# A change to a kernel

A Trainium2 kernel in raw Bass. Each change is traced through the code before it is run; then its result is given, and at the end why.

## The inputs

The reference program's inputs, by name, type and shape:

~~~text
x: float32 [32, 112, 256]
ctx_768: float32 [32, 375, 192]
L0_xattn_Wq: float32 [256, 512]
L0_xattn_Wk: float32 [192, 512]
L0_xattn_Wv: float32 [192, 512]
L0_xattn_Wout: float32 [512, 256]
L0_xattn_bout: float32 [256]
L0_ffn_Wr: float32 [256, 8]
L0_ffn_rb: float32 [8]
L0_ffn_W1: float32 [8, 256, 512]
L0_ffn_W2: float32 [8, 512, 256]
L0_ffn_W3: float32 [8, 256, 512]
L0_ffn_Ws1: float32 [256, 512]
L0_ffn_Ws2: float32 [512, 256]
L0_ffn_Ws3: float32 [256, 512]
~~~

## The kernel

This version passes the check below. Parts that the changes do not touch are left out, as marked.

~~~python
from contextlib import ExitStack
import concourse.bass as bass
from concourse import mybir
F32 = mybir.dt.float32
F32R = mybir.dt.float32r
U32 = mybir.dt.uint32
ALU = mybir.AluOpType
ACT = mybir.ActivationFunctionType
AX = mybir.AxisListType
EPS = 1e-5
def wait(eng, sem, count):
    if not isinstance(count, int) or count > 0:
        eng.wait_ge(sem, count)
# ... lines 14 to 38 left out
        before = among(PROLOGUE)
    else:
        before = among(PROLOGUE) - ("w" in kinds) + among(names_of(1, False)) * p
# ... lines 42 to 76 left out
def build(nc, x, ctx, Wq, Wk, Wv, Wout, bout, Wr, rb, W1, W2, W3, Ws1, Ws2, Ws3, out):
    B, N, D = x.shape
# ... lines 79 to 83 left out
    E, _, H = W1.shape
    TOKENS = B * N
# ... lines 86 to 88 left out
    PAIRS = B // 2
# ... lines 90 to 93 left out
    TILES = TOKENS // 128
    CHUNK = 512
    CHUNKS = TOKENS // CHUNK
    TC = CHUNK // 128
    MH = H // 128
    PIECES = 6
    DONE_TILES = 2
# ... lines 101 to 110 left out
    sem = lambda name: top.enter_context(nc.semaphore(name))
    with top:
        stage = sb("stage", [128, 4096])
        w_hi1 = sb("w_hi1", [128, PIECES * 512], F32R)
# ... lines 115 to 130 left out
        bank = [banks[i // 2][:, i % 2, :] for i in range(8)]
# ... lines 132 to 148 left out
def attention(nc, g):
    (x, ctx, Wq, Wk, Wv, Wout, bout, Ws1, Ws2, Ws3) = (g[k] for k in "x ctx Wq Wk Wv Wout bout Ws1 Ws2 Ws3".split())
    (N, D, M, ME, INNER, HEADS, DH, KR, KT, CT, PAIRS, N2, QSCALE) = (
        g[k] for k in "N D M ME INNER HEADS DH KR KT CT PAIRS N2 QSCALE".split())
    (stage, w_hi1, w_lo1, ident, bank, banks, weights_in, bout_in, x1, x1_stored, sw_hi, x1_dram, load_expert, shared_piece) = (
        g[k] for k in "stage w_hi1 w_lo1 ident bank banks weights_in bout_in x1 x1_stored sw_hi x1_dram load_expert shared_piece".split())
    (x1_first, xn2, stats2, mean_var2, var_eps2, rstd2, minus_half2, eps2, firstT_hi, firstT_lo, second_bias) = (
        g[k] for k in "x1_first xn2 stats2 mean_var2 var_eps2 rstd2 minus_half2 eps2 firstT_hi firstT_lo second_bias".split())
    (wr, rb_sb, wr_split, first_logits, router_in, W1, W2, W3, Wr, rb, PIECES, TC, CHUNK, E) = (
        g[k] for k in "wr rb_sb wr_split first_logits router_in W1 W2 W3 Wr rb PIECES TC CHUNK E".split())
    (wsplit, half_in, half_hi, half_lo, stage_free, HALVES, sw_ready) = (
        g[k] for k in "wsplit half_in half_hi half_lo stage_free HALVES sw_ready".split())
    outf, z_first, DONE_TILES, H, MH, x1_second, first_rows = (
# ... lines 162 to 165 left out
    sem = lambda name: own.enter_context(nc.semaphore(name))
    with own:
# ... lines 168 to 200 left out
        sil = [stage[:, 3072 + i * 512:3584 + i * 512] for i in range(2)]
        hid = [ctx_in[i][:].rearrange("p t c -> p (t c)")[:, 0:512] for i in range(2)]
        hT_hi, hT_lo = [[w[:, i, :].rearrange("p (m n) -> p m n", m=MH) for i in range(2)] for w in (wk_hi, wk_lo)]
# ... lines 204 to 271 left out
        def _(sp):
# ... lines 273 to 315 left out
            def body(p, two_more=True):
                first = isinstance(p, int) and p == 0
# ... lines 318 to 366 left out
        def _(pool):
# ... lines 368 to 386 left out
            def split_values(name, b, n_hi, n_v, at_v):
# ... lines 388 to 394 left out
                pool.tensor_tensor(v_both[b][:, t, :, 1, :], raw, v_both[b][:, t, :, 0, :].bitcast(F32),
                                   ALU.subtract).then_inc(v_ready, 1)
            def add_bout(i, n):
                pool.wait_ge(res_loaded[i], 16 * n)
                pool.tensor_tensor(x_res[i][:], x_res[i][:], bout_sb[:], ALU.add).then_inc(res_biased, 1)
            def split_piece(h, m):
# ... lines 401 to 403 left out
                pool.tensor_tensor(raw.bitcast(F32R), raw, hi.bitcast(F32), ALU.subtract).then_inc(half_lo, 1)
            def lo_of_weights(p, m):
# ... lines 406 to 408 left out
                for j in (2 * m, 2 * m + 1):
                    cols = slice(j * 512, (j + 1) * 512)
                    pool.wait_ge(sw_hi, j + 1)
                    pool.tensor_tensor(w_lo1[:, cols], shared_piece(j), w_hi1[:, cols].bitcast(F32),
                                       ALU.subtract).then_inc(sw_ready, 1)
# ... lines 414 to 422 left out
            def normalise(p, s):
                two = slice(2 * (s % 2), 2 * (s % 2) + 2)
                pool.wait_ge(inv_ready, 8 * p + s + 1)
                pool.tensor_tensor(probs[:, two, :], probs[:, two, :],
                                   inv_sum[:, 2 * s:2 * s + 2].rearrange("p (e o) -> p e o", o=1).to_broadcast([N, 2, M]),
                                   ALU.mult).then_inc(probs_ready, 1)
            def first_rstd_of():
                pool.wait_ge(norm_consts2, 2)
                pool.wait_ge(first_var, 1)
                pool.tensor_tensor(var_eps2[:], mean_var2[:, :, 1], eps2[:], ALU.add).then_inc(first_var_eps, 1)
                pool.wait_ge(first_var_eps, 1)
                pool.tensor_tensor(rstd2[:], var_eps2[:], minus_half2[:], ALU.pow).then_inc(first_rstd, 1)
            def second_rstd_of():
                pool.wait_ge(second_var, 1)
                pool.tensor_tensor(var_eps2[:], mean_var2[:, :, 1], eps2[:], ALU.add).then_inc(second_var_eps, 1)
# ... lines 438 to 443 left out
            def body(p):
                first = isinstance(p, int) and p == 0
# ... lines 446 to 492 left out
            pool.tensor_tensor(second_bias[:], mean_var2[:, :, 0], rstd2[:], ALU.mult).then_inc(second_product, 1)
            pool.wait_ge(second_product, 1)
            pool.tensor_scalar(second_bias[:], second_bias[:], -1.0, None, ALU.mult).then_inc(second_bias_ready, 1)
            pool.wait_ge(second_bias_ready, 1)
        @block.scalar
        def _(act):
# ... lines 499 to 505 left out
            def unit(n_made, name, b, ps, n_v=None, at_v=None):
                act.wait_ge(unit_made, n_made)
                if name[0] == "x":
                    act.activation(xT_hi[:], ps[:, 0:2 * N2].rearrange("p (k n) -> p k n", k=2),
                                   ACT.Copy).then_inc(unit_hi, 1)
                elif name[0] == "t":
                    act.activation(firstT_hi[:, int(name[1]), :], ps[:], ACT.Copy).then_inc(unit_hi, 1)
                elif name[0] == "q":
                    act.activation(q_hi[:, heads_of(name), :, :], ps_q(ps), ACT.Copy).then_inc(unit_hi, 1)
                elif name[0] == "k":
                    act.activation(k_hi[b][:, int(name[1]), :], ps[:, 0:ME], ACT.Copy).then_inc(unit_hi, 1)
                elif name[0] == "v":
                    wait(act, v_ready, n_v - 2)
                    act.activation(v_raw[at_v][:], ps[0:KR, :], ACT.Copy).then_inc(unit_hi, 1)
# ... lines 520 to 526 left out
            def ctx_hi(i, n, p=None):
# ... lines 528 to 530 left out
                act.activation(cT_hi[i][:], ctx_in[i][:], ACT.Copy).then_inc(ctx_hi_ready[i], 1)
# ... lines 532 to 543 left out
            def copy_cross(p, s):
                act.wait_ge(o_made, 8 * p + s + 1)
                act.activation(o_cross[:], o_parts(O_BANK)[64:128, :, 0, :], ACT.Copy).then_inc(cross_ready, 1)
            def high_of_sums(p, s):
                act.wait_ge(sum_ready, 8 * p + s + 1)
                act.activation(oT_hi[s // 4][:, s % 4, :], o_sum, ACT.Copy).then_inc(o_hi_ready, 1)
            def hi_of_piece(h, m):
                act.wait_ge(half_in, 48 * (h + 1))
                act.activation(stage[:, m * 512:(m + 1) * 512].bitcast(F32R), stage[:, 1536 + m * 512:2048 + m * 512],
                               ACT.Copy).then_inc(half_hi, 1)
            def hi_of_weights(p, m):
# ... lines 555 to 558 left out
                for j in (2 * m, 2 * m + 1):
                    act.activation(w_hi1[:, j * 512:(j + 1) * 512], shared_piece(j), ACT.Copy).then_inc(sw_hi, 1)
            def shared_unit(p, name):
# ... lines 562 to 564 left out
                if name[0] == "g":
                    act.activation(sil[t % 2], ps[:], ACT.Silu).then_inc(unit_hi, 1)
                else:
                    act.activation(hT_hi[t % 2], ps.rearrange("p (m n) -> p m n", m=MH), ACT.Copy).then_inc(unit_hi, 1)
# ... lines 569 to 576 left out
            def high_of_probs(p, s):
                act.wait_ge(pT_made, 8 * p + s + 1)
                wait(act, o_made, 8 * p + s - 1)
                act.activation(pT_hi[:, s % 2, :, :, :],
                               PT_BANKS[0:KR, :, 0:KT * N].rearrange("p e (t n) -> p t e n", t=KT),
                               ACT.Copy).then_inc(pT_hi_ready, 1)
            def exponential(p, s, e):
                h = 2 * s + e
                act.wait_ge(max_ready, 8 * p + s + 1)
                wait(act, pT_made, 8 * p + s - 1)
                act.activation(probs[:, h % 4, :], S_BANKS[0:N, e, 0:M], ACT.Exp, bias=neg_max[:, h:h + 1],
                               accum_out=row_sum[:, h:h + 1]).then_inc(exp_ready, 1)
            def body(p):
                first = isinstance(p, int) and p == 0
# ... lines 591 to 658 left out
                if isinstance(p, int) and p == 0:
                    act.wait_ge(router_in, 32)
                    act.activation(wr_split[:, :, 0:E], wr[:], ACT.Copy).then_inc(wr_hi_ready, 1)
# ... lines 662 to 731 left out
        def _(dve):
            def statistics(n):
                wait(dve, rstd_ready, n - 1)
# ... lines 735 to 750 left out
            def unit(n_hi, name, b, ps):
                dve.wait_ge(unit_hi, n_hi)
                if name[0] == "x":
                    dve.tensor_tensor(xT_lo[:], ps[:, 0:2 * N2].rearrange("p (k n) -> p k n", k=2),
                                      xT_hi[:].bitcast(F32), ALU.subtract).then_inc(unit_done, 1)
                elif name[0] == "t":
                    dve.tensor_tensor(firstT_lo[:, int(name[1]), :], ps[:], firstT_hi[:, int(name[1]), :].bitcast(F32),
                                      ALU.subtract).then_inc(unit_done, 1)
                elif name[0] == "q":
                    heads = heads_of(name)
                    dve.tensor_tensor(q_lo[:, heads, :, :], ps_q(ps), q_hi[:, heads, :, :].bitcast(F32),
                                      ALU.subtract).then_inc(unit_done, 1)
                elif name[0] == "k":
                    m = int(name[1])
                    dve.tensor_tensor(k_lo[b][:, m, :], ps[:, 0:ME], k_hi[b][:, m, :].bitcast(F32),
                                      ALU.subtract).then_inc(unit_done, 1)
            def residual(count, i, n_res, n_store, ps):
                dve.wait_ge(unit_made, count)
                dve.wait_ge(res_biased, n_res)
                wait(dve, x1_stored[i], 16 * (n_store + i))
                dve.tensor_tensor(x1[i][:], ps[0:N, 0:D], x_res[i][:], ALU.add).then_inc(unit_done, 1)
            def ctx_lo(i, n):
                dve.wait_ge(ctx_hi_ready[i], n)
                dve.tensor_tensor(cT_lo[i][:], ctx_in[i][:], cT_hi[i][:].bitcast(F32),
                                  ALU.subtract).then_inc(ctx_lo_ready[i], 1)
# ... lines 776 to 789 left out
            def shared_unit(p, name, ps):
                t = int(name[1])
                if name[0] == "u":
                    dve.wait_ge(unit_made, unit_count(p, True, name))
                    dve.wait_ge(unit_hi, split_count(p, True, f"g{t}"))
                    dve.tensor_tensor(hid[t % 2], ps[:], sil[t % 2], ALU.mult).then_inc(unit_done, 1)
                elif name[0] == "h":
                    dve.wait_ge(unit_hi, split_count(p, True, name))
                    dve.tensor_tensor(hT_lo[t % 2], ps.rearrange("p (m n) -> p m n", m=MH), hT_hi[t % 2].bitcast(F32),
                                      ALU.subtract).then_inc(unit_done, 1)
                else:
                    dve.wait_ge(unit_made, unit_count(p, True, name))
                    dve.tensor_tensor(x1_first[:, t, :], x1_first[:, t, :], ps[:, 0:D], ALU.add).then_inc(unit_done, 1)
# ... lines 803 to 823 left out
            def low_of_probs(p, s):
                dve.wait_ge(pT_hi_ready, 8 * p + s + 1)
                dve.tensor_tensor(pT_lo[:, s % 2, :, :, :],
                                  PT_BANKS[0:KR, :, 0:KT * N].rearrange("p e (t n) -> p t e n", t=KT),
                                  pT_hi[:, s % 2, :, :, :].bitcast(F32), ALU.subtract).then_inc(pT_ready, 1)
# ... lines 829 to 831 left out
            def add_cross(p, s):
                dve.wait_ge(cross_ready, 8 * p + s + 1)
                dve.tensor_tensor(o_most[:], o_parts(O_BANK)[0:DH, :, 1, :], o_cross[:], ALU.add).then_inc(most_ready, 1)
# ... lines 835 to 840 left out
            def low_of_sums(p, s):
                dve.wait_ge(o_hi_ready, 8 * p + s + 1)
                dve.tensor_tensor(oT_lo[s // 4][:, s % 4, :], o_sum, oT_hi[s // 4][:, s % 4, :].bitcast(F32),
                                  ALU.subtract).then_inc(o_ready, 1)
# ... lines 845 to 860 left out
            def low_of_router():
                dve.wait_ge(wr_hi_ready, 1)
                dve.tensor_tensor(wr_split[:, :, E:], wr[:], wr_split[:, :, 0:E].bitcast(F32), ALU.subtract).then_inc(wr_ready, 1)
            def body(p):
                first = isinstance(p, int) and p == 0
# ... lines 866 to 1014 left out
        def _(pe):
# ... lines 1016 to 1023 left out
            def open_unit(name, ps, before):
# ... lines 1025 to 1027 left out
                if name[0] == "k":
                    cols = heads_cols(name)
# ... lines 1030 to 1050 left out
            def unit(name, ps, before):
# ... lines 1052 to 1062 left out
                elif name[0] == "q":
                    for m in range(2):
                        cols = slice((2 * int(name[1]) + m) * 128, (2 * int(name[1]) + m + 1) * 128)
# ... lines 1066 to 1107 left out
            def shared_down(p, t):
# ... lines 1109 to 1113 left out
                cols = [slice(2048 + m * D, 2048 + (m + 1) * D) for m in range(MH)]
# ... lines 1115 to 1156 left out
            def scores(p, last, s):
# ... lines 1158 to 1163 left out
                wait(pe, exp_ready, 16 * p + 2 * s)
# ... lines 1165 to 1170 left out
            def sums(p, s):
# ... lines 1172 to 1175 left out
                wait(pe, o_ready, 8 * p + s)
# ... lines 1177 to 1183 left out
            def turn_probs(p, s):
                pe.wait_ge(probs_ready, 8 * p + s + 1)
                wait(pe, pT_ready, 8 * p + s)
# ... lines 1187 to 1191 left out
            def body(p):
                first = isinstance(p, int) and p == 0
# ... lines 1194 to 1302 left out
def experts(nc, g):
    (outf, x1_dram, wsplit, xs_dram, HALVES, ROW, CAP, TOKENS) = (
        g[k] for k in "outf x1_dram wsplit xs_dram HALVES ROW CAP TOKENS".split())
    PAIRS, wr_split, first_logits, rb_sb, x1_stored, first_x, first_rows, z_first, DONE_TILES, x1_second = (
# ... lines 1307 to 1309 left out
    (D, E, H, TILES, CHUNK, CHUNKS, TC, MH, PIECES, RSCALE) = (
        g[k] for k in "D E H TILES CHUNK CHUNKS TC MH PIECES RSCALE".split())
    (stage, w_hi1, w_lo1, ident, bank) = (g[k] for k in "stage w_hi1 w_lo1 ident bank".split())
    BLOCK = 128
    BLOCKS = (2 * TOKENS - 1) // BLOCK + E
    SHARED_FIRST = TILES - DONE_TILES
    STEPS = [("S", t) for t in range(DONE_TILES, TILES)] + [("R", j) for j in range(BLOCKS)]
    LAST = len(STEPS)
    RANK_STEPS = [3 * c + 1 for c in range(CHUNKS)]
    SLOT = PIECES * 1024
# ... lines 1320 to 1324 left out
    sem = lambda name: own.enter_context(nc.semaphore(name))
    with own:
        ring = sb("ring", [128, 2 * SLOT + TILES * D], F32R)
        acc = ring[:, 2 * SLOT:2 * SLOT + TILES * D].bitcast(F32).rearrange("p (t d) -> p t d", d=D)
# ... lines 1329 to 1333 left out
        hT_hi = [sb(f"hT_hi{i}", [128, MH, BLOCK], F32R) for i in range(2)]
        hT_lo = [sb(f"hT_lo{i}", [128, MH, BLOCK], F32R) for i in range(2)]
# ... lines 1336 to 1341 left out
        FREE = TC * 2 * ROW
        sil = [stage[:, FREE + i * H:FREE + (i + 1) * H] for i in range(2)]
        hid = [sb(f"hid{i}", [128, H]) for i in range(2)]
# ... lines 1345 to 1353 left out
        both = sb("both", [128, TILES, E], F32R)
        both_sum = sb("both_sum", [128, E])
        seen = sb("seen", [128, CHUNKS + 1, E], F32R)
        at = sb("at", [128, TC, E])
# ... lines 1358 to 1363 left out
        dump, earlier = sb("dump", [128, BLOCKS + 1]), sb("earlier", [128, BLOCKS + 1])
# ... lines 1365 to 1384 left out
        A3, A1, HT, YB, XB = bank[0:2], bank[2:4], bank[4], bank[5], bank[6:8]
        x1_loaded = [sem(f"x1_loaded{c}") for c in range(CHUNKS)]
# ... lines 1387 to 1397 left out
        chosen_ready, chosen_exp, shares_ready = sem("chosen_ready"), sem("chosen_exp"), sem("shares_ready")
        z_stored = sem("z_stored")
        a3_made, a1_made, sil_ready, hid_ready = sem("a3_made"), sem("a1_made"), sem("sil_ready"), sem("hid_ready")
        t_made, h_hi_ready, h_ready = sem("t_made"), sem("h_hi_ready"), sem("h_ready")
        y_made, y_added, y_copied = sem("y_made"), sem("y_added"), sem("y_copied")
        xg_in = [sem(f"xg_in{i}") for i in range(4)]
        to_row_ready = sem("to_row_ready")
        xr_made, xr_hi_ready, xr_ready = sem("xr_made"), sem("xr_hi_ready"), sem("xr_ready")
# ... lines 1406 to 1417 stand in the diff
            return sum(kind == "R" for kind, _ in STEPS[:g])
        def step_of(j):
            return SHARED_FIRST + j
        block = own.enter_context(nc.Block())
        @block.sync
        def _(sp):
            x1_rows = x1_dram.rearrange("(t p) d -> p t d", p=128)
            for c in [2, 0, 1] + list(range(3, CHUNKS)):
                if c == CHUNKS - 1:
                    for i in range(2):
                        sp.wait_ge(x1_stored[i], 16 * (PAIRS + i))
                ts = slice(max(c * TC, DONE_TILES), (c + 1) * TC)
                sp.dma_start(acc[:, ts, :], x1_rows[:, ts, :]).then_inc(x1_loaded[c], 16)
            def fill(e):
                for k in range(2):
                    cols = slice((e % 3) * SLOT + k * SLOT // 2, (e % 3) * SLOT + (k + 1) * SLOT // 2)
                    sp.dma_start(ring[:, cols].bitcast(F32).rearrange("p (m n) -> p m n", m=PIECES),
                                 wsplit[2 * e + k].rearrange("m p n -> p m n")).then_inc(ring_in, 16)
            def store_z(c):
                ts = slice(max(c * TC, DONE_TILES), (c + 1) * TC)
                sp.wait_ge(y_added, TC * (c + 1) - DONE_TILES)
                sp.dma_start(z_rows[:, ts, :], acc[:, ts, :]).then_inc(z_stored, 16)
# ... lines 1440 to 1447 left out
            for e in range(E):
                end = sp.value_load(row_end[0:1, e:e + 1], min_val=0, max_val=E * CAP - BLOCK)
                sp.dma_start(xs_dram[bass.ds(end, BLOCK), :], zero_row[:]).then_inc(padded, 16)
# ... lines 1451 to 1453 left out
            for i in range(3):
                sp.wait_ge(scattered[i], 16 * 2 * TC * ((CHUNKS + 2 - i) // 3))
            for j in range(AHEAD):
                row = sp.value_load(from_row[0:1, j:j + 1], min_val=0, max_val=E * CAP - BLOCK)
                sp.dma_start(xg[j][:], xs_dram[bass.ds(row, BLOCK), :]).then_inc(xg_in[j], 16)
            for c in range(5, CHUNKS):
                store_z(c)
            sp.wait_ge(z_stored, 16 * CHUNKS)
            for e in range(2, E):
                sp.wait_ge(ring_in, 32 * e)
                if e > 2:
                    sp.wait_ge(y_made, sp.value_load(ring_free[0:1, e - 2:e - 1], min_val=1, max_val=LAST))
# ... lines 1466 to 1469 left out
        def _(pool):
            def rstd_of(c):
                pool.wait_ge(var_ready, c - 1)
                pool.wait_ge(xn_ready, TC * (c - 1))
                pool.tensor_scalar(var_eps[:], mean_var[:, :, 1], EPS, 1.0, ALU.add, ALU.mult).then_inc(var_eps_ready, 1)
# ... lines 1475 to 1477 left out
                pool.tensor_tensor(nbias[:], mean_var[:, :, 0], rstd[:], ALU.mult).then_inc(nbias_half, 1)
                pool.wait_ge(nbias_half, c - 1)
                pool.tensor_scalar(nbias[:], nbias[:], -1.0, None, ALU.mult).then_inc(rstd_ready, 1)
# ... lines 1481 to 1509 left out
            def scatter_rows(c):
# ... lines 1511 to 1517 left out
                for i in range(2):
                    for t in range(TC):
                        n = i * TC + t
                        if n in SCATTER_STEPS:
                            pool.wait_ge(hid_ready, RANK_STEPS[c] + SCATTER_STEPS[n] + 1)
# ... lines 1523 to 1526 left out
            def scatter_y(j):
# ... lines 1528 to 1535 left out
                if j == 0:
                    pool.wait_ge(z_stored, 16 * CHUNKS)
                pool.wait_ge(y_copied, j + 1)
                pool.indirect_dma_start(
                    out=outf[:, :], out_offset=bass.IndirectOffsetOnAxis(ap=to_row[:, j:j + 1], axis=0),
                    in_=y_sb[j % 4], in_offset=None, bounds_check=TOKENS - 1, oob_is_err=False,
                    compute_op=ALU.add).then_inc(y_out[j % 2], 16)
# ... lines 1543 to 1550 left out
            for c in range(CHUNKS):
                exp_of(c)
                if c + 2 < CHUNKS:
                    rstd_of(c + 2)
                scatter_rows(c)
                if c + 2 < CHUNKS:
                    ids(c + 2)
            pool.wait_ge(plan_ready, 1)
            for j in range(BLOCKS):
                scatter_y(j)
        @block.scalar
        def _(act):
# ... lines 1563 to 1575 stand in the diff
                act.activation(hT_hi[g % 2][:], HT[:].rearrange("p (m n) -> p m n", m=MH), ACT.Copy).then_inc(h_hi_ready, 1)
            def copy_y(g):
                j = STEPS[g][1]
                act.wait_ge(y_made, g + 1)
                wait(act, y_out[j % 2], 16 * (j // 2 - 1))
                act.wait_ge(to_row_ready, j + 1)
                act.activation(y_sb[j % 4], YB[:, 0:D], ACT.Copy, scale=share[:, j:j + 1]).then_inc(y_copied, 1)
            def hi_of_block(j):
                act.wait_ge(xr_made, j + 1)
                if j >= 2:
                    act.wait_ge(a1_made, step_of(j - 2) + 1)
                act.activation(xr_hi[j % 2][:], XB[j % 2][:, 0:2 * BLOCK].rearrange("p (k n) -> p k n", k=2),
                               ACT.Copy).then_inc(xr_hi_ready, 1)
            def gather(j):
                act.wait_ge(xr_made, j - 3)
                act.wait_ge(to_row_ready, j - 3)
                row = act.value_load(from_row[0:1, j:j + 1], min_val=0, max_val=E * CAP - BLOCK)
                act.dma_start(xg[j % 4][:], xs_dram[bass.ds(row, BLOCK), :]).then_inc(xg_in[j % 4], 16)
            def copies_of_first():
                for t in range(TC):
                    src = first_x[:, t, :].rearrange("p (o d) -> p o d", o=1).to_broadcast([128, 2, D])
                    act.activation(rows[0][:, t, :, 0:D], src, ACT.Copy).then_inc(rows_copied, 1)
            def normed(c):
                wait(act, rstd_ready, c - 1)
# ... lines 1600 to 1603 left out
                for t in range(TC):
                    x1_rows = acc[:, c * TC + t, :] if c > 1 else x1_second[:, t, :]
# ... lines 1606 to 1608 left out
            def hi_of_x(c):
                for k in range(2):
                    act.wait_ge(xT_made, 2 * (c - 1) + k + 1)
                    if c >= 2 and k == 0:
                        before = max([b for b in range(c) if XT_BUF[b] == XT_BUF[c]], default=None)
                        if before is not None:
                            act.wait_ge(a1_made, TC * (before + 1) - DONE_TILES)
                    act.activation(xT_hi[c][:, k, :], XB[k][:], ACT.Copy).then_inc(xT_hi_ready, 1)
# ... lines 1617 to 1640 left out
        def _(dve):
            links = [0]
            def statistics(c):
                dve.wait_ge(x1_loaded[c], 16)
# ... lines 1645 to 1648 left out
                wait(dve, rstd_ready, c - 2)
# ... lines 1650 to 1652 left out
            def lo_of_x(c):
                for k in range(2):
                    dve.wait_ge(xT_hi_ready, 2 * (c - 1) + k + 1)
                    dve.tensor_tensor(xT_lo[c][:, k, :], XB[k][:], xT_hi[c][:, k, :].bitcast(F32),
                                      ALU.subtract).then_inc(xT_ready, 1)
# ... lines 1658 to 1661 left out
            def take_picks(c):
                ts = slice(c * TC, (c + 1) * TC)
                wait(dve, logits_made, c)
                src = (XB[0] if c > 0 else first_logits)[:, 0:TC * 2 * E].rearrange("p (t e) -> p t e", e=2 * E)
                linked(dve.tensor_scalar(part[:], src[:, :, E:], RSCALE, None, ALU.mult))
                dve.scalar_tensor_tensor(logits[:, ts, :], src[:, :, 0:E], RSCALE, part[:],
                                         ALU.mult, ALU.add).then_inc(logits_ready, 1)
# ... lines 1669 to 1686 left out
                dve.tensor_tensor(seen[:, c + 1, :], seen[:, c, :].bitcast(F32), both_sum[:],
                                  ALU.add).then_inc(both_ready, 1)
            def take_slots(c):
                ts = slice(c * TC, (c + 1) * TC)
# ... lines 1691 to 1695 left out
                dve.tensor_tensor(rows[c % 3][:, :, :, D + 1].rearrange("p t i -> p i t"), chosen_e[:],
                                  total_inv[:].rearrange("p (o t) -> p o t", o=1).to_broadcast([128, 2, TC]),
                                  ALU.mult).then_inc(shares_ready, 1)
                dve.wait_ge(ranks_made, c + 1)
                dve.tensor_tensor(at[:], XB[1][:, 0:TC * E].rearrange("p (t e) -> p t e", t=TC),
                                  base_e[:].rearrange("p (o e) -> p o e", o=1).to_broadcast([128, TC, E]),
                                  ALU.add).then_inc(ranks_read, 1)
# ... lines 1703 to 1707 left out
                dve.tensor_copy(slot_u[:, :, ts], slot_f[:]).then_inc(slots_ready, 1)
            def plan_experts():
# ... lines 1710 to 1712 left out
                dve.tensor_tensor(row_end[:], count[:], base_e[:], ALU.add).then_inc(ends_ready, 1)
# ... lines 1714 to 1732 left out
            def plan_sums():
                dve.tensor_reduce(expert1[:], past[:], AX.X, ALU.add)
                for n in range(3):
                    last = dve.tensor_reduce(of_block[:, n, :], past_of[:, n], AX.X, ALU.add)
                linked(last)
            def plan_rows():
                dve.tensor_scalar(last_row[:], blocks_f[:, E - 1:E], float(BLOCK), float((E - 1) * CAP - BLOCK),
                                  ALU.mult, ALU.add)
                dve.tensor_scalar(ring_at[:], of_block[:, 0, :], float(SLOT), None, ALU.mult)
                dve.tensor_scalar(ring_need[:], expert1[:], 32.0, None, ALU.mult)
                dve.tensor_scalar(ring_free[:], blocks_up[:], float(SHARED_FIRST), None, ALU.add)
                dve.tensor_tensor(within[:], iota_j[:], of_block[:, 1, :], ALU.subtract)
                linked(dve.tensor_scalar(first_row[:], expert1[:], float(CAP), -float(CAP), ALU.mult, ALU.add))
                dve.scalar_tensor_tensor(row_f[:], within[:], float(BLOCK), first_row[:], ALU.mult, ALU.add)
                linked(dve.scalar_tensor_tensor(left[:], within[:], -float(BLOCK), of_block[:, 2, :], ALU.mult, ALU.add))
                dve.tensor_scalar(from_row[:], row_f[:], last_row[:, 0:1], None, ALU.min)
                linked(dve.scalar_tensor_tensor(must_f[:, 1:BLOCKS], within[:, 1:BLOCKS], 0.0, earlier[:, 0:BLOCKS - 1],
                                                ALU.is_le, ALU.add))
                dve.tensor_scalar(must_land[:, 1:BLOCKS], must_f[:, 1:BLOCKS], 16.0, None, ALU.mult)
                dve.scalar_tensor_tensor(outside[:], left[:], iota_p[:, 0:1], dump[:, 0:BLOCKS], ALU.is_le,
                                         ALU.mult).then_inc(plan_ready, 1)
            def take_chosen(c):
                ts = slice(c * TC, (c + 1) * TC)
                linked(dve.tensor_tensor(picked[:], pick[:, :, ts, :],
                                         logits[:, ts, :].rearrange("p (o t) e -> p o t e", o=1).to_broadcast([128, 2, TC, E]),
                                         ALU.mult))
                linked(dve.tensor_reduce(chosen[:], picked[:], AX.X, ALU.add))
                linked(dve.tensor_tensor(most[:], chosen[:, 0, :], chosen[:, 1, :], ALU.max))
                dve.tensor_tensor(chosen[:], chosen[:],
                                  most[:].rearrange("p (o t) -> p o t", o=1).to_broadcast([128, 2, TC]),
                                  ALU.subtract).then_inc(chosen_ready, 1)
            def hidden(g):
                dve.wait_ge(sil_ready, g + 1)
# ... lines 1766 to 1778 stand in the diff
            def lo_of_block(j):
                dve.wait_ge(xr_hi_ready, j + 1)
                dve.tensor_tensor(xr_lo[j % 2][:], XB[j % 2][:, 0:2 * BLOCK].rearrange("p (k n) -> p k n", k=2),
                                  xr_hi[j % 2][:].bitcast(F32), ALU.subtract).then_inc(xr_ready, 1)
            def rows_of_block(j):
# ... lines 1784 to 1804 stand in the diff
                if 0 <= j < BLOCKS:
                    lo_of_block(j)
                    rows_of_block(j)
                if g < SHARED_FIRST:
                    c, at_step = (g + 3) // 3, (g + 1) % 3
                    if at_step == 0:
                        if c < CHUNKS:
                            take_picks(c)
                    elif at_step == 1:
                        if c < CHUNKS:
                            lo_of_x(c)
                        if 0 <= c - 1 < CHUNKS:
                            take_chosen(c - 1)
                    elif c + 1 < CHUNKS:
# ... lines 1819 to 1828 left out
        @block.tensor
        def _(pe):
            ring_off = {}
            def six(o, xs, ws):
                for k in range(2):
                    (hi, lo), (whi, wlo) = xs[k], ws[k]
                    pe.matmul(o, hi, whi, start=(k == 0), stop=False)
                    pe.matmul(o, hi, wlo, start=False, stop=False)
# ... lines 1837 to 1848 stand in the diff
                return last
            def tokens(g):
                n = STEPS[g][1]
                return [(xr_hi[n % 2][:, k, :], xr_lo[n % 2][:, k, :]) for k in range(2)]
            def weights_up(g, first):
                off = ring_off[STEPS[g][1]]
                at = [k * SLOT // 2 + (0 if first else H) for k in range(2)]
                return [(ring[:, bass.ds(off + a, H)], ring[:, bass.ds(off + a + 3 * H, H)]) for a in at]
            def weights_down(g, m):
                off = ring_off[STEPS[g][1]]
                a = (m // 2) * SLOT // 2 + 2 * H + (m % 2) * D
                return ring[:, bass.ds(off + a, D)], ring[:, bass.ds(off + a + 3 * H, D)]
            def up3(g):
                kind, n = STEPS[g]
                if kind == "R":
                    pe.wait_ge(xr_ready, n + 1)
# ... lines 1865 to 1904 stand in the diff
                wait(pe, y_copied, routed_done(g))
                ws = [weights_down(g, m) for m in range(MH)]
                for n in range(2):
                    for m in range(MH):
                        pe.matmul(YB[:, 0:D], hT_hi[g % 2][:, m, :], ws[m][n], start=(m == 0 and n == 0), stop=False)
                pe.wait_ge(h_ready, g + 1)
                for m in range(MH):
                    mm = pe.matmul(YB[:, 0:D], hT_lo[g % 2][:, m, :], ws[m][0], start=False, stop=(m == MH - 1))
                mm.then_inc(y_made, 1)
            def turn_block(j):
                pe.wait_ge(xg_in[j % 4], 16 * (j // 4 + 1))
                wait(pe, xr_ready, j - 1)
                if j < 2:
                    pe.wait_ge(plan_ready, 1)
                for k in range(2):
                    mm = pe.transpose(XB[j % 2][:, k * BLOCK:(k + 1) * BLOCK], xg[j % 4][:, k * 128:(k + 1) * 128], ident[:])
                mm.then_inc(xr_made, 1)
            def turn_rows(c):
                pe.wait_ge(xn_ready, TC * c)
                wait(pe, xT_ready, 2 * (c - 1))
                wait(pe, logits_ready, c)
                wait(pe, ranks_read, c - 1)
# ... lines 1927 to 1931 left out
            def router(c):
                pe.wait_ge(xT_ready, 2 * c)
                for t in range(TC):
                    tok = slice(t * 128, (t + 1) * 128)
                    for k in range(2):
                        for hl, v in enumerate((xT_hi[c], xT_lo[c])):
# ... lines 1938 to 1940 left out
            def ranks(c):
                pe.wait_ge(both_ready, c + 1)
                wait(pe, xT_ready, 2 * min(c + 1, CHUNKS - 1))
# ... lines 1944 to 1948 left out
                for t in range(TC - 1):
                    pe.matmul(o[:, (t + 1) * E:TC * E].rearrange("p (t e) -> p t e", e=E), ones[:],
                              both[:, b + t:b + t + 1, :].to_broadcast([128, TC - 1 - t, E]), start=False, stop=False)
                pe.matmul(o[:, 0:TC * E].rearrange("p (t e) -> p t e", e=E), ones[:],
                          seen[:, c:c + 1, :].to_broadcast([128, TC, E]), start=False, stop=True).then_inc(ranks_made, 1)
            def counts():
                pe.wait_ge(logits_ready, CHUNKS)
                pe.matmul(XB[0][:, 0:E], ones[:], seen[:, CHUNKS, :], start=True, stop=True).then_inc(counts_made, 1)
# ... lines 1957 to 1962 stand in the diff
                    up1(g)
                j = g + 2 - SHARED_FIRST
                if 0 <= j < BLOCKS:
                    turn_block(j)
                if g < SHARED_FIRST:
                    c, at_step = (g + 3) // 3, (g + 1) % 3
                    if at_step == 1 and c < CHUNKS:
                        turn_rows(c)
                    if at_step == 2 and c < CHUNKS:
                        router(c)
                    if g in RANK_STEPS:
                        ranks(RANK_STEPS.index(g))
                        if g == RANK_STEPS[-1]:
                            counts()
                if g + 1 < LAST and STEPS[g + 1][0] == "R":
                    n = STEPS[g + 1][1]
# ... lines 1979 to 1986 stand in the diff
        'L0_ffn_Wr', 'L0_ffn_rb', 'L0_ffn_W1', 'L0_ffn_W2', 'L0_ffn_W3', 'L0_ffn_Ws1', 'L0_ffn_Ws2', 'L0_ffn_Ws3']
def kernel(**inputs):
    import numpy as _np
    import concourse.bacc as _bacc
    from concourse import mybir as _mybir
    from concourse.bass_utils import run_bass_kernel_spmd as _run
    nc = _bacc.Bacc("TRN2", target_bir_lowering=False, num_devices=1)
    arrays, args = {}, []
# ... lines 1995 to 2009 left out
~~~

## The check

Each version is built for the chip and then run in the instruction-level simulator with its race detector on. The run must end, and the outputs must be finite and agree with the reference within bounds. A version can fail by a data race, a semaphore race, a deadlock, NaN or inf, wrong values, a read of memory that it has not written, or a refusal by the build. The simulator fills memory that was never written with NaN and refuses most reads of bytes that still belong to an earlier tile.

## Change 1, to the kernel above

~~~diff
--- before.py
+++ after.py
@@ -1406,12 +1406,21 @@
         landed, y_out = sem("landed"), [sem(f"y_out{i}") for i in range(2)]
         ring_in, zero_ready, padded = sem("ring_in"), sem("zero_ready"), sem("padded")
         PAIR = 2 * BLOCK
-        shT_hi, shT_lo = ([t[:].rearrange("p m n -> p (m n)").rearrange("p (m n) -> p m n", m=2) for t in ts]
-                          for ts in (hT_hi, hT_lo))
-        YS = [HT[:, 0:D], YB[:, 0:D]]
-        def pair_of(u):
-            t = DONE_TILES + 2 * (u // 2)
-            return t // TC, slice((t % TC) * BLOCK, (t % TC) * BLOCK + PAIR)
+        shT_hi, shT_lo = ([t[:].rearrange("p m n -> p (m n)") for t in ts] for ts in (hT_hi, hT_lo))
+        SUMS = [A3[1], HT, A1[1], YB]
+        def chunk_of(u):
+            return (u + DONE_TILES) // TC
+        def tiles_of(c):
+            return range(TC * c if c else DONE_TILES, TC * (c + 1))
+        def sum_of(c, i):
+            return SUMS[i][:, (c % 2) * D:(c % 2 + 1) * D]
+        def parts_of(u):
+            if chunk_of(u) == 0:
+                return [(i, 2 * u + m, slice(m * PAIR + i * BLOCK, m * PAIR + (i + 1) * BLOCK))
+                        for i in range(2) for m in range(2)]
+            return [(i, (u - DONE_TILES) % MH, slice(i * BLOCK, (i + 1) * BLOCK)) for i in range(TC)]
+        def up_bank(g):
+            return g % 2 if g >= SHARED_FIRST else 0
         def shared_done(g):
             return sum(kind == "S" for kind, _ in STEPS[:g])
         def routed_done(g):
@@ -1563,13 +1572,12 @@
             def silu(g):
                 act.wait_ge(a3_made, g + 1)
                 wait(act, hid_ready, g - 1)
-                act.activation(sil[g % 2], A3[g % 2][:], ACT.Silu).then_inc(sil_ready, 1)
+                act.activation(sil[g % 2], A3[up_bank(g)][:], ACT.Silu).then_inc(sil_ready, 1)
             def hi_of_hidden(g):
                 if g < SHARED_FIRST:
                     act.wait_ge(hid_ready, g + 1)
-                    wait(act, y_made, 2 * (g // 2))
-                    act.activation(shT_hi[g % 2], hid[g % 2][:].rearrange("p (m n) -> p m n", m=2),
-                                   ACT.Copy).then_inc(h_hi_ready, 1)
+                    wait(act, y_made, g - 1)
+                    act.activation(shT_hi[g % 2], hid[g % 2][:], ACT.Copy).then_inc(h_hi_ready, 1)
                     return
                 act.wait_ge(t_made, routed_done(g) + 1)
                 wait(act, y_made, max(g - 1, SHARED_FIRST))
@@ -1766,13 +1774,13 @@
                 dve.wait_ge(a1_made, g + 1)
                 wait(dve, h_ready, g - 1)
                 wait(dve, t_made, routed_done(max(g - 1, 0)))
-                dve.tensor_tensor(hid[g % 2][:], A1[g % 2][:], sil[g % 2], ALU.mult).then_inc(hid_ready, 1)
+                dve.tensor_tensor(hid[g % 2][:], A1[up_bank(g)][:], sil[g % 2], ALU.mult).then_inc(hid_ready, 1)
             def lo_of_hidden(g):
                 dve.wait_ge(h_hi_ready, g + 1)
                 if g < SHARED_FIRST:
-                    wait(dve, y_made, 2 * (g // 2))
-                    dve.tensor_tensor(shT_lo[g % 2], hid[g % 2][:].rearrange("p (m n) -> p m n", m=2),
-                                      shT_hi[g % 2].bitcast(F32), ALU.subtract).then_inc(h_ready, 1)
+                    wait(dve, y_made, g - 1)
+                    dve.tensor_tensor(shT_lo[g % 2], hid[g % 2][:], shT_hi[g % 2].bitcast(F32),
+                                      ALU.subtract).then_inc(h_ready, 1)
                     return
                 dve.tensor_tensor(hT_lo[g % 2][:], HT[:].rearrange("p (m n) -> p m n", m=MH),
                                   hT_hi[g % 2][:].bitcast(F32), ALU.subtract).then_inc(h_ready, 1)
@@ -1784,21 +1792,22 @@
                 dve.wait_ge(xg_in[j % 4], 16 * (j // 4 + 1))
                 dve.tensor_tensor(to_row[:, j:j + 1], xg[j % 4][:, D:D + 1].bitcast(U32), outside[:, j:j + 1], ALU.max)
                 dve.tensor_copy(share[:, j:j + 1], xg[j % 4][:, D + 1:D + 2]).then_inc(to_row_ready, 1)
-            def add_y(g):
-                t = STEPS[g][1]
-                if t < 2 * TC:
-                    dve.wait_ge(x1_loaded[t // TC], 16)
-                dve.wait_ge(y_made, g + 1)
-                dve.tensor_tensor(acc[:, t, :], acc[:, t, :], YS[g % 2], ALU.add).then_inc(y_added, 1)
+            def add_y(c):
+                if c < 2:
+                    dve.wait_ge(x1_loaded[c], 16)
+                dve.wait_ge(y_made, TC * (c + 1) - DONE_TILES)
+                for i, t in enumerate(tiles_of(c)):
+                    dve.tensor_tensor(acc[:, t, :], acc[:, t, :], sum_of(c, i), ALU.add).then_inc(y_added, 1)
             dve.wait_ge(consts, 1)
             dve.wait_ge(seen_zero, 1)
             take_picks(0)
             for g in range(LAST + 2):
-                if g % 2 and 3 <= g <= SHARED_FIRST + 1:
-                    add_y(g - 3)
-                    add_y(g - 2)
                 if 1 <= g <= LAST:
                     lo_of_hidden(g - 1)
+                if g == SHARED_FIRST:
+                    add_y(CHUNKS - 1)
+                elif 3 <= g < SHARED_FIRST and chunk_of(g - 1) > chunk_of(g - 2):
+                    add_y(chunk_of(g - 2))
                 if g < LAST:
                     hidden(g)
                 j = g + 2 - SHARED_FIRST
@@ -1837,12 +1846,13 @@
                     mm = pe.matmul(o, lo, whi, start=False, stop=(k == 1))
                 return mm
             def up_shared(o, u, first):
-                c, at = pair_of(u)
-                for mm in range(2):
+                c = chunk_of(u)
+                at = slice(0, CHUNK) if c else slice(DONE_TILES * BLOCK, CHUNK)
+                for mm, m in enumerate([(u - DONE_TILES) % MH] if c else [2 * u, 2 * u + 1]):
                     for k in range(2):
-                        base = 1024 - 1024 * first + k * H + (2 * (u % 2) + mm) * 128
+                        base = 1024 - 1024 * first + k * H + m * 128
                         whi, wlo = w_hi1[:, base:base + 128], w_lo1[:, base:base + 128]
-                        ps = o[:, mm * PAIR:(mm + 1) * PAIR]
+                        ps = o[:, 0:CHUNK] if c else o[:, mm * PAIR:(mm + 1) * PAIR]
                         pe.matmul(ps, whi, xT_hi[c][:, k, at], start=(k == 0), stop=False)
                         pe.matmul(ps, whi, xT_lo[c][:, k, at], start=False, stop=False)
                         last = pe.matmul(ps, wlo, xT_hi[c][:, k, at], start=False, stop=(k == 1))
@@ -1865,40 +1875,43 @@
                     pe.wait_ge(ring_in, pe.value_load(ring_need[0:1, n:n + 1], min_val=32, max_val=32 * E))
                 elif n % TC == 0 and n > 0:
                     pe.wait_ge(xT_ready, 2 * (n // TC))
-                wait(pe, sil_ready, g - 1)
+                wait(pe, sil_ready, g - 1 if g > SHARED_FIRST else g)
+                if g == SHARED_FIRST + 1:
+                    pe.wait_ge(y_added, SHARED_FIRST - 3)
                 if kind == "S":
-                    up_shared(A3[g % 2], g, False).then_inc(a3_made, 1)
+                    up_shared(A3[0], g, False).then_inc(a3_made, 1)
                     return
-                six(A3[g % 2][:], tokens(g), weights_up(g, False)).then_inc(a3_made, 1)
+                six(A3[up_bank(g)][:], tokens(g), weights_up(g, False)).then_inc(a3_made, 1)
             def up1(g):
-                wait(pe, hid_ready, g - 1)
+                wait(pe, hid_ready, g - 1 if g > SHARED_FIRST else g)
+                if g == SHARED_FIRST + 1:
+                    pe.wait_ge(y_added, SHARED_FIRST - 1)
                 if STEPS[g][0] == "S":
-                    up_shared(A1[g % 2], g, True).then_inc(a1_made, 1)
+                    up_shared(A1[0], g, True).then_inc(a1_made, 1)
                     return
-                six(A1[g % 2][:], tokens(g), weights_up(g, True)).then_inc(a1_made, 1)
+                six(A1[up_bank(g)][:], tokens(g), weights_up(g, True)).then_inc(a1_made, 1)
             def turn(g):
                 pe.wait_ge(hid_ready, g + 1)
                 wait(pe, h_ready, g)
                 if g == SHARED_FIRST:
-                    pe.wait_ge(y_added, SHARED_FIRST)
+                    pe.wait_ge(y_added, SHARED_FIRST - 2)
                 for m in range(MH):
                     mm = pe.transpose(HT[:, m * BLOCK:(m + 1) * BLOCK], hid[g % 2][:, m * BLOCK:(m + 1) * BLOCK], ident[:])
                 mm.then_inc(t_made, 1)
-            def down_shared(q):
-                pe.wait_ge(h_hi_ready, 2 * q + 2)
-                wait(pe, y_added, 2 * q)
-                cols = [slice(2048 + m * D, 2048 + (m + 1) * D) for m in range(MH)]
-                tiles = [slice(i * BLOCK, (i + 1) * BLOCK) for i in range(2)]
-                for i, at in enumerate(tiles):
+            def down_shared(u):
+                c = chunk_of(u)
+                pe.wait_ge(h_hi_ready, u + 1)
+                if c >= 2:
+                    pe.wait_ge(y_added, TC * (c - 1) - DONE_TILES)
+                for i, m, at in parts_of(u):
+                    cols = slice(2048 + m * D, 2048 + (m + 1) * D)
                     for n, w in enumerate((w_hi1, w_lo1)):
-                        for m in range(MH):
-                            pe.matmul(YS[i], shT_hi[m // 2][:, m % 2, at], w[:, cols[m]], start=(n == 0 and m == 0), stop=False)
-                pe.wait_ge(h_ready, 2 * q + 2)
-                for i, at in enumerate(tiles):
-                    for m in range(MH):
-                        mm = pe.matmul(YS[i], shT_lo[m // 2][:, m % 2, at], w_hi1[:, cols[m]], start=False,
-                                       stop=(m == MH - 1))
-                    mm.then_inc(y_made, 1)
+                        pe.matmul(sum_of(c, i), shT_hi[u % 2][:, at], w[:, cols], start=(m == 0 and n == 0), stop=False)
+                pe.wait_ge(h_ready, u + 1)
+                for i, m, at in parts_of(u):
+                    cols = slice(2048 + m * D, 2048 + (m + 1) * D)
+                    mm = pe.matmul(sum_of(c, i), shT_lo[u % 2][:, at], w_hi1[:, cols], start=False, stop=(m == MH - 1))
+                mm.then_inc(y_made, 1)
             def down(g):
                 pe.wait_ge(h_hi_ready, g + 1)
                 wait(pe, y_added, shared_done(g))
@@ -1957,6 +1970,10 @@
             for g in range(LAST + 1):
                 if g < LAST:
                     up3(g)
+                if 2 <= g <= SHARED_FIRST:
+                    down_shared(g - 2)
+                if g == SHARED_FIRST:
+                    down_shared(g - 1)
                 if g > SHARED_FIRST:
                     turn(g - 1)
                 if g < LAST:
@@ -1979,8 +1996,6 @@
                     if n == 0:
                         pe.wait_ge(plan_ready, 1)
                     ring_off[n] = pe.value_load(ring_at[0:1, n:n + 1], min_val=0, max_val=2 * SLOT)
-                if 2 <= g <= SHARED_FIRST and g % 2 == 0:
-                    down_shared(g // 2 - 1)
                 if g > SHARED_FIRST:
                     down(g - 1)
 _INS = ['x', 'ctx_768', 'L0_xattn_Wq', 'L0_xattn_Wk', 'L0_xattn_Wv', 'L0_xattn_Wout', 'L0_xattn_bout',
~~~

### Trace

1. Hunks, in order.
 - Names: `shT_hi/lo` become flat [128,512]. `SUMS` uses A3[1], HT, A1[1], YB (banks 1, 4, 3, 5), split into column halves by `c % 2`. `up_bank` sends shared steps to banks 0 and 2.
 - `silu`, `hi_of_hidden`: bank choice; wait `y_made >= g-1`.
 - `hidden`, `lo_of_hidden`: the same on Vector.
 - `add_y(c)`: one call per chunk, after `lo_of_hidden`.
 - `up_shared`: one 128-row hidden slice over 512 tokens; chunk 0 uses two slices over 256 tokens.
 - `up3`, `up1`, `turn`: new waits on `sil_ready`, `hid_ready`, `y_added`.
 - `down_shared(u)`: one per step, partial sums held across steps.
 - PE loop: `down_shared` moves between `up3` and `up1`; the old call is removed.

2. Index coverage. With D=256 and H=512, MH=4 and TC=4. `chunk_of(u) = (u+2)//4` gives u=0,1 -> 0; 2..5 -> 1; 6..9 -> 2. In chunk 0, u=0 makes m=0,1 and u=1 makes m=2,3 over columns 256:512 (tiles 2 and 3). `parts_of` reads `m*PAIR + i*BLOCK`, matching the columns `mm*PAIR` that `up_shared` writes. For u=2..5, `(u-2)%4` gives m=0..3, and `i*BLOCK` picks tiles 4..7. The last unit SF-1, with SF = TILES-2, has m=3. Every hidden slice and tile is covered once.

3. Operand shapes. `o[:, 0:CHUNK]` is 512 fp32, exactly one bank, and the moving operand is 512 columns. `shT_hi[u%2][:, at]` is [128 hidden, 128 tokens], and `w[:, cols]` is [128 hidden, 256]. `sum_of` is 256 columns at 0 or 256. `hT_hi` is [128, 4, 128], so the flat view has 512 columns, matching `hid`. All are legal for TensorE.

4. Does `start` destroy a sum? The Trainium skill's PSUM page says `first_mm` clears the written-bits of the whole bank and keeps the data. Bank 1 holds chunk c in one half and c+1 in the other. `start=(m == 0 and n == 0)` occurs for chunk c+1 only after PE has issued the last product of chunk c. That group is closed, and matmuls complete in program order. No later accumulation of chunk c depends on those bits. Within a bank only one i is live, so tile i=1 of chunk 0 (HT) cannot clear tile i=0 (A3[1]). Across u=2..5 nothing else writes bank 1, because `up_bank` returns 0. The held sums survive.

5. A3[0] and A1[0] are now single. `up3(g)` waits `sil_ready >= g` for g <= SF, so silu(g-1) has read bank 0. `up1(g)` waits `hid_ready >= g`, so hidden(g-1) has read bank 2. At g=SF (even, as TILES is a multiple of 4) bank 0 is used under the same wait. At SF+1 the banks are 1 and 3; at SF+2 bank 0 waits `sil_ready >= SF+1`, which includes silu(SF). These close.

6. Handover of the sum banks. The last `add_y` raises `y_added` from SF-4 to SF. Bank 1 is read by the first add, value SF-3: `up3(SF+1)` waits that. HT is read second, SF-2: `turn(SF)` waits that. Bank 3 is read third, SF-1: `up1(SF+1)` waits that. YB is read fourth, SF: `down(SF)` waits `shared_done(g)` = SF. Each matches.

7. Is shT overwritten early? `hi_of_hidden(g)` and `lo_of_hidden(g)` wait `y_made >= g-1`. The increment is now one per unit, on the last lo matmul, so this covers `down_shared(g-2)`, the last reader of slot g%2. At g=2 the wait is 1. The shared total is SF, so routed waits keep their base.

8. Deadlock, first trips. At PE g=2, `up3(2)` needs silu(1), then `down_shared(0)` needs `h_ready` 1, from Vector at g=1. `up1(2)` needs hidden(1). At g=3 Vector runs lo(2), which needs `y_made >= 1`, then `add_y(0)` needs 2. That is `down_shared(1)` in PE iteration 3, before `up1(3)`, needing only `h_ready` 2. Middle trip: at g=7 `add_y(1)` needs `y_made` 6, from `down_shared(5)` in PE iteration 7, again before `up1(7)`. `down_shared(6)` waits `y_added` 2, reached at Vector g=3. No cycle appears.

9. Deadlock, last trip. At PE g=SF, `down_shared(SF-2)` and `down_shared(SF-1)` run after `up3(SF)`. The second needs `h_ready` SF, which Vector reaches at g=SF before `add_y(CHUNKS-1)`. That add needs `y_made` SF and does not depend on `up1(SF)`. The `store_z` of the last chunk then frees `z_stored`, ahead of fill(2), which overwrites `acc`. `up3(SF)` was already ahead of the last shared down product. The ACT loop order is left out. The visible needs of silu(g-1) lie in PE work issued before `up3(g)`, so the tighter wait closes as far as printed.

10. xT lifetime: `hi_of_x` waits `a1_made >= TC*(before+1)-DONE_TILES`, the count after the last unit of chunk `before` under both mappings. The xT readiness wait fires at g=2, 6, 10, the same steps at which `chunk_of` rises. `add_y(0)` and `add_y(1)` wait `x1_loaded`; later chunks were waited for in `statistics`. These close.

11. Half reuse: chunk 2 rewrites half 0 of the sum banks. `down_shared(6)` waits `y_added >= 4*1-2 = 2`, so both adds of chunk 0 are done. For c=3 the wait is 6, after chunk 1. No overlapping bytes are unordered.

12. Is the other half of a bank touched while Vector reads? `down_shared(6)`, in PE iteration 8, writes half 0 of bank 1. `add_y(1)` at Vector g=7 reads half 1. Its hi matmuls need `h_hi_ready` 7; its lo matmuls need `h_ready` 7, signalled just before `add_y(1)`. `up3(8)` needs silu(7), whose own `hid_ready` wait reaches hidden(5). No printed wait proves `add_y(1)` done, and the Trainium skill's PSUM page says to guard by bank and quadrant, since disjoint columns still collide. This is a real gap in ordering, over disjoint bytes.

13. How near is the overlap? `add_y(1)` can start once `down_shared(5)` ends. PE then runs `up1(7)`, `router(3)`, `ranks(2)` and `up3(8)`; the first and the last are each six 512-column matmuls, about 1.3 us warm by the skill's gap formula, so about 2.6 us for those two. Four Vector adds of 256 PSUM elements take about 0.4 us each, 1.6 us together, and start with the bank that PE will write first. lo(6) is normally done by then. The accesses are separated by timing, though not by a semaphore. `down_shared(7)` comes after `up1(8)`, which needs hidden(7), issued behind the adds.

14. Weighing: indices, groups, counts and handovers close. The riskiest access is the first down product of a chunk into the other half of a bank Vector is draining. The byte ranges are closed by `pe.wait_ge(y_added, TC * (c - 1) - DONE_TILES)`; the bank itself is kept apart only by time. A bank-level ordering check would give B. The forecast is a pass, with that reservation.

Verdict before the run: it passes the check (chance of passing: 69 in 100).

### Result

The version failed with a data race.

~~~text
PsumBankConflict: PSUM bank conflict (core 0): PE WRITE(banks0) and the earlier DVE READ(banks0) both use PSUM bank 1, partitions 0-31, and nothing orders them: the earlier instruction is DVE instruction #1301 and engine PE is only synchronized with DVE instructions through #1284.
Prior Instruction I-6620 : DVE TensorTensor wait:S[y_made]>=2 out=[dt.float32@ring_set+12800:[[19456, 128], [1, 256]]] in=[dt.float32@ring_set+12800:[[19456, 128], [1, 256]], dt.float32@banks0_set+512:[[1024, 128], [1, 256]]] op=AluOpType.add  update:S[y_added]++1
Current Instruction I-8109 :  PE Matmult wait:S[h_hi_ready]>=3 out=[dt.float32@banks0_set+768:[[1024, 128], [1, 256]]] in=[dt.float32r@w_hi1_set+2048:[[3072, 128], [1, 256]], dt.float32r@hT_hi0_set:[[512, 128], [1, 128]]] start_tensor_calc=True stop_tensor_calc=False tile_size=(128, 128) tile_position=(0, 0) 
~~~

## Trying a fix

Step 12 found this fault, one chunk later. In the message, PE's `h_hi_ready` >=3 is `down_shared(2)`, writing `banks0_set+768`; DVE's `y_made` >=2 is `add_y(0)`, reading `banks0_set+512`. Both use bank 1. Every chunk boundary needs the preceding chunk's adds awaited.

~~~diff
--- before.py
+++ after.py
@@ -1902,6 +1902,5 @@
                 c = chunk_of(u)
                 pe.wait_ge(h_hi_ready, u + 1)
-                if c >= 2:
-                    pe.wait_ge(y_added, TC * (c - 1) - DONE_TILES)
+                wait(pe, y_added, TC * c - DONE_TILES)
                 for i, m, at in parts_of(u):
                     cols = slice(2048 + m * D, 2048 + (m + 1) * D)
~~~

Chunk 1 now waits for 2 adds and chunk 2 for 6, covering all four sum banks and the older half reuse; chunk 0 waits for nothing. No cycle appears: `add_y(0)` stands at Vector g=3 and needs `down_shared(1)` from PE iteration 3, while the wait is in iteration 4. The pattern repeats every four steps. The remaining risk is a fault this one hid, chiefly in left-out ACT and Vector loop lines. Chance of passing: 86 in 100.

The patched version passed the check.

The run confirms that the race is gone and that the check finds no fault behind it; the patched version was not run on a chip. The patch cures the fault. It gives up the overlap of a chunk's first products with the adds of the chunk before, which the alternating column halves were meant to allow. One wait for all those adds is coarser than a wait per bank would be, which no run tried.

## Why change 1 failed

The deciding rule is in the message and on the Trainium skill's PSUM page: a TensorE write and a VectorE read of one bank and quadrant must be ordered, even at disjoint columns. Before the change, `wait(pe, y_added, 2 * q)` ordered every earlier add before the sum banks were written again.

A chip is exposed too: if the accesses overlap in time, the skill page gives `PSUM_COLLISION` and mostly wrong read data. Whether they would overlap is not run.

The trace in hindsight. Step 12 reached the mechanism at the next boundary, `down_shared(6)` against `add_y(1)`, and called it "a real gap in ordering". Step 13 then set it aside because the accesses are "separated by timing", and step 14 forecast a pass. A duration estimate is no order, and the check asks that something order the pair. Step 12's own citation of the bank and quadrant rule should have settled the forecast as a failure.

Step 11 ended with "No overlapping bytes are unordered". That is true but uses bytes as the test, where the bank decides. It also tried only c = 2 and c = 3. The first trip, c = 1 at u = 2, has no `y_added` wait at all under `if c >= 2:`, and it is the one reported.

The patched version closes the step 12 gap as well: `down_shared(6)` now waits for 6.

To carry over. When a change double-buffers PSUM sums in two column halves of one bank, check that waits order each TensorE write to one half against every access by another engine to the other half in the same quadrant, whichever comes first. Include the first trip where a wait is conditional. Estimated durations do not close such a gap.
